# A change to a kernel

A Trainium2 kernel in Tile. Each change is traced through the code before it is run; then its result is given, and at the end why.

## The inputs

From the reference program:

~~~python
kernel_name = 'mk_xattn_seq_d4_seqx_r8_d3ba6f'
~~~

The reference program's inputs, by name, type and shape:

~~~text
x: float32 [32, 64, 256]
ctx_2048: float32 [32, 64, 256]
mask_1x1xSxS2_fc1: float32 [1, 1, 64, 64]
mask_Bx1xSxS2_ff1: float32 [32, 1, 64, 64]
mask_BxS2_bf1: bool [32, 64]
L0_xattn_ln1_s: float32 [256]
L0_xattn_ln1_b: float32 [256]
L0_xattn_w_qkv: float32 [256, 768]
L0_xattn_b_qkv: float32 [768]
L0_xattn_w_ao: float32 [256, 256]
L0_xattn_b_ao: float32 [256]
L0_xattn_ln2_s: float32 [256]
L0_xattn_ln2_b: float32 [256]
L0_xattn_w_q: float32 [256, 256]
L0_xattn_b_q: float32 [256]
L0_xattn_w_kv: float32 [256, 512]
L0_xattn_b_kv: float32 [512]
L0_xattn_w_co: float32 [256, 256]
L0_xattn_b_co: float32 [256]
L0_xattn_ln3_s: float32 [256]
L0_xattn_ln3_b: float32 [256]
L0_xattn_w1: float32 [256, 1024]
L0_xattn_b1: float32 [1024]
L0_xattn_w2: float32 [1024, 256]
L0_xattn_b2: float32 [256]
L1_xattn_ln1_w: float32 [256]
L1_xattn_ln1_b: float32 [256]
L1_xattn_ln2_w: float32 [256]
L1_xattn_ln2_b: float32 [256]
L1_xattn_maa_x: float32 [256]
L1_xattn_maa_w1: float32 [256, 160]
L1_xattn_maa_w2: float32 [5, 32, 256]
L1_xattn_maa_stack: float32 [1, 5, 256]
L1_xattn_time_decay: float32 [256]
L1_xattn_td_w1: float32 [256, 64]
L1_xattn_td_w2: float32 [64, 256]
L1_xattn_u: float32 [32, 8, 1]
L1_xattn_Wr: float32 [256, 256]
L1_xattn_Wk: float32 [256, 256]
L1_xattn_Wv: float32 [256, 256]
L1_xattn_Wg: float32 [256, 256]
L1_xattn_Wo: float32 [256, 256]
L1_xattn_gn_w: float32 [256]
L1_xattn_gn_b: float32 [256]
L1_xattn_ffn_maa_k: float32 [256]
L1_xattn_ffn_maa_r: float32 [256]
L1_xattn_Wfk: float32 [256, 256]
L1_xattn_Wfr: float32 [256, 256]
L1_xattn_Wfv: float32 [256, 256]
L2_xattn_ln1_scale: float32 [256]
L2_xattn_ln1_offset: float32 [256]
L2_xattn_wq1: float32 [256, 2048]
L2_xattn_bq1: float32 [2048]
L2_xattn_wk1: float32 [256, 2048]
L2_xattn_bk1: float32 [2048]
L2_xattn_wv1: float32 [256, 2048]
L2_xattn_bv1: float32 [2048]
L2_xattn_wo1: float32 [2048, 256]
L2_xattn_bo1: float32 [256]
L2_xattn_bias_k1: float32 [1, 1, 16, 128]
L2_xattn_bias_v1: float32 [1, 1, 16, 128]
L2_xattn_ln2_scale: float32 [256]
L2_xattn_ln2_offset: float32 [256]
L2_xattn_wq2: float32 [256, 2048]
L2_xattn_bq2: float32 [2048]
L2_xattn_wk2: float32 [256, 2048]
L2_xattn_bk2: float32 [2048]
L2_xattn_wv2: float32 [256, 2048]
L2_xattn_bv2: float32 [2048]
L2_xattn_wo2: float32 [2048, 256]
L2_xattn_bo2: float32 [256]
L2_xattn_bias_k2: float32 [1, 1, 16, 128]
L2_xattn_bias_v2: float32 [1, 1, 16, 128]
L2_xattn_ln_mlp_scale: float32 [256]
L2_xattn_ln_mlp_offset: float32 [256]
L2_xattn_w_fc1: float32 [256, 1024]
L2_xattn_b_fc1: float32 [1024]
L2_xattn_w_fc2: float32 [1024, 256]
L2_xattn_b_fc2: float32 [256]
L3_xattn_ln1_w: float32 [256]
L3_xattn_ln1_b: float32 [256]
L3_xattn_q_w: float32 [256, 256]
L3_xattn_q_b: float32 [256]
L3_xattn_k_w: float32 [256, 256]
L3_xattn_k_b: float32 [256]
L3_xattn_v_w: float32 [256, 256]
L3_xattn_v_b: float32 [256]
L3_xattn_cproj_w: float32 [256, 256]
L3_xattn_cproj_b: float32 [256]
L3_xattn_ln2_w: float32 [256]
L3_xattn_ln2_b: float32 [256]
L3_xattn_fc_w: float32 [256, 1024]
L3_xattn_fc_b: float32 [1024]
L3_xattn_proj_w: float32 [1024, 256]
L3_xattn_proj_b: float32 [256]
~~~

## The kernel

This version passes the check below.

~~~python
import math
from contextlib import ExitStack, contextmanager
import concourse.bass as bass
import concourse.tile as tile
from concourse import mybir
from concourse._compat import with_exitstack
F32 = mybir.dt.float32
U8 = mybir.dt.uint8
AF = mybir.ActivationFunctionType
ALU = mybir.AluOpType
AX = mybir.AxisListType
P = 128
B, S, D = 32, 64, 256
NT = B * S
G = 4
GT = NT // G
GB = B // G
NC = D // P
EPS = 1e-05
FMAX = 3.4028234663852886e38
WSLOT = 2048
C_ID, C_ONES, C_HB, C_HB8, C_SEL, C_GAT, C_M0, C_M1 = 0, 128, 256, 384, 512, 1536, 2560, 2561
C_N = 2562
VECS = [
    ("L0_xattn_ln1_s", 2), ("L0_xattn_ln1_b", 2), ("L0_xattn_b_qkv", 6), ("L0_xattn_b_ao", 2),
    ("L0_xattn_ln2_s", 2), ("L0_xattn_ln2_b", 2), ("L0_xattn_b_q", 2), ("L0_xattn_b_kv", 4),
    ("L0_xattn_b_co", 2), ("L0_xattn_ln3_s", 2), ("L0_xattn_ln3_b", 2), ("L0_xattn_b1", 8),
    ("L0_xattn_b2", 2),
    ("L1_xattn_ln1_w", 2), ("L1_xattn_ln1_b", 2), ("L1_xattn_ln2_w", 2), ("L1_xattn_ln2_b", 2),
    ("L1_xattn_maa_x", 2), ("L1_xattn_maa_stack", 10), ("L1_xattn_time_decay", 2),
    ("L1_xattn_u", 2), ("L1_xattn_gn_w", 2), ("L1_xattn_gn_b", 2), ("L1_xattn_ffn_maa_k", 2),
    ("L1_xattn_ffn_maa_r", 2),
    ("L2_xattn_ln1_scale", 2), ("L2_xattn_ln1_offset", 2), ("L2_xattn_bq1", 16),
    ("L2_xattn_bk1", 16), ("L2_xattn_bo1", 2), ("L2_xattn_bias_k1", 16), ("L2_xattn_bias_v1", 16),
    ("L2_xattn_ln2_scale", 2), ("L2_xattn_ln2_offset", 2), ("L2_xattn_bq2", 16),
    ("L2_xattn_bk2", 16), ("L2_xattn_bo2", 2), ("L2_xattn_bias_k2", 16), ("L2_xattn_bias_v2", 16),
    ("L2_xattn_ln_mlp_scale", 2), ("L2_xattn_ln_mlp_offset", 2), ("L2_xattn_b_fc1", 8),
    ("L2_xattn_b_fc2", 2),
    ("L3_xattn_ln1_w", 2), ("L3_xattn_ln1_b", 2), ("L3_xattn_q_b", 2), ("L3_xattn_k_b", 2),
    ("L3_xattn_v_b", 2), ("L3_xattn_cproj_b", 2), ("L3_xattn_ln2_w", 2), ("L3_xattn_ln2_b", 2),
    ("L3_xattn_fc_b", 8), ("L3_xattn_proj_b", 2),
]
VAT, _n = {}, 0
for _name, _c in VECS:
    VAT[_name] = _n
    _n += _c
NV = _n
L0A, L0B, L0C, L0D, L1A, L1B, L1C, L2A = 0, 1, 2, 3, 4, 5, 6, 7
L2F1, L2F2, L3A, L3B, L3C, NSLOT = 23, 24, 25, 26, 27, 28
@with_exitstack
def kernel_body(
    ctx: ExitStack,
    tc: tile.TileContext,
    xT: bass.AP,
    cT: bass.AP,
    s0: bass.AP,
    m_self: bass.AP,
    m_cross: bass.AP,
    m_key: bass.AP,
    vecs: bass.AP,
    vrow: bass.AP,
    wts: bass.AP,
    cst: bass.AP,
    out: bass.AP,
    upto: int = 4,
):
    nc = tc.nc
    V, A, PL, PE = nc.vector, nc.scalar, nc.gpsimd, nc.tensor
    cp = ctx.enter_context(tc.tile_pool(name="cp", bufs=1))
    xp = ctx.enter_context(tc.tile_pool(name="xp", bufs=1))
    wp = ctx.enter_context(tc.tile_pool(name="wp", bufs=5))
    lp = ctx.enter_context(tc.tile_pool(name="lp", bufs=2))
    psum = {}
    @contextmanager
    def psum_banks(single, double):
        n = f"{single}{len(psum)}"
        with (
            tc.tile_pool(name=f"b1_{n}", bufs=single, space=bass.MemoryType.PSUM) as psum[1],
            tc.tile_pool(name=f"b2_{n}", bufs=double, space=bass.MemoryType.PSUM) as psum[2],
        ):
            yield
    def bank(name):
        return psum[1].tile([P, 512], F32, tag="b1", name=name)
    def banks(name):
        return psum[2].tile([P, 2, 512], F32, tag="b2", name=name)
    ct = cp.tile([P, C_N], F32, name="ct")
    nc.sync.dma_start(ct[:, :C_SEL], cst[:, :C_SEL])
    nc.sync.dma_start(ct[:, C_SEL:], cst[:, C_SEL:])
    vt = cp.tile([P, NV], F32, name="vt")
    nc.sync.dma_start(vt, vecs)
    eps = cp.tile([P, 1], F32, name="eps")
    V.memset(eps, EPS)
    ident = ct[:, C_ID : C_ID + P]
    ones = ct[:, C_ONES : C_ONES + P]
    hb = ct[:, C_HB : C_HB + P]
    hb8 = ct[:, C_HB8 : C_HB8 + P]
    m0 = ct[:, C_M0 : C_M0 + 1]
    m1 = ct[:, C_M1 : C_M1 + 1]
    def vec(name, i=0):
        at = VAT[name] + i
        return vt[:, at : at + 1]
    xs, cs = [], []
    for g in range(G):
        xg = xp.tile([P, NC, GT], F32, name=f"x{g}")
        nc.sync.dma_start(xg, xT[:, g])
        xs.append(xg)
        if g == 0:
            w_first = wp.tile([P, WSLOT], F32, tag="w", name="w_first")
            nc.sync.dma_start(w_first, wts[L0A])
    for g in range(G):
        cg = xp.tile([P, NC, GT], F32, name=f"c{g}")
        nc.gpsimd.dma_start(cg, cT[:, g])
        cs.append(cg)
    def slot(i):
        if i == L0A:
            return w_first
        w = wp.tile([P, WSLOT], F32, tag="w", name=f"w{i}")
        nc.sync.dma_start(w, wts[i])
        return w
    def linear(ps, w, at, n, m, y, k=NC, cols=P):
        for kc in range(k):
            o = at + kc * n + m * P
            PE.matmul(ps, w[:, o : o + cols], y[:, kc, :], start=(kc == 0), stop=(kc == k - 1))
    def norm(xg, mat, wname, bname, pool, nm, shared=True, y=None):
        xc = pool.tile([P, NC, GT], F32, tag="n_xc", name=f"xc_{nm}")
        sq = pool.tile([P, NC, GT], F32, tag="n_sq", name=f"sq_{nm}")
        if y is None:
            y = pool.tile([P, NC, GT], F32, tag="n_y", name=f"y_{nm}")
        if shared:
            mp = bank(f"mp_{nm}")
            for c in range(NC):
                PE.matmul(mp, mat, xg[:, c, :], start=(c == 0), stop=(c == NC - 1))
            V.tensor_tensor(xc, xg, mp.unsqueeze(1).to_broadcast([P, NC, GT]), ALU.subtract)
            A.activation(sq, xc, AF.Square)
            vp = bank(f"vp_{nm}")
            for c in range(NC):
                PE.matmul(vp, mat, sq[:, c, :], start=(c == 0), stop=(c == NC - 1))
            rs = pool.tile([P, GT], F32, tag="n_rs", name=f"rs_{nm}")
            A.activation(rs, vp, AF.Sqrt, bias=eps)
            V.reciprocal(rs, rs)
            PL.tensor_tensor(y, xc, rs.unsqueeze(1).to_broadcast([P, NC, GT]), ALU.mult)
        else:
            mp = banks(f"mp_{nm}")
            for c in range(NC):
                PE.matmul(mp[:, c, :], mat, xg[:, c, :], start=True, stop=True)
            V.tensor_tensor(xc, xg, mp, ALU.subtract)
            A.activation(sq, xc, AF.Square)
            vp = banks(f"vp_{nm}")
            for c in range(NC):
                PE.matmul(vp[:, c, :], mat, sq[:, c, :], start=True, stop=True)
            A.activation(sq, vp, AF.Sqrt, bias=eps)
            V.reciprocal(sq, sq)
            PL.tensor_tensor(y, xc, sq, ALU.mult)
        for c in range(NC):
            V.tensor_scalar(y[:, c, :], y[:, c, :], vec(wname, c), vec(bname, c), ALU.mult, ALU.add)
        return y
    def softmax(s, src, n, keys, pool, nm, scale=1.0):
        mx = pool.tile([P, n], F32, tag="sm_mx", name=f"mx_{nm}")
        V.tensor_reduce(mx, src, AX.X, ALU.max)
        mb = mx
        if len(src.shape) == 4:
            mb = mx.rearrange("p (a b) -> p a b", a=src.shape[1])
        to = s
        if len(src.shape) == 4:
            to = s.rearrange("p (a b) k -> p a b k", a=src.shape[1])
        V.tensor_tensor(to, src, mb.unsqueeze(len(mb.shape)).to_broadcast(list(src.shape)), ALU.subtract)
        A.activation(s, s, AF.Exp, scale=scale)
        sm = pool.tile([P, n], F32, tag="sm_sum", name=f"sm_{nm}")
        V.tensor_reduce(sm, s, AX.X, ALU.add)
        V.reciprocal(sm, sm)
        return sm
    def interleave(parts, lag, most=2):
        parts, going, turn = list(parts), [], lag
        while parts or going:
            if parts and len(going) < most and (turn >= lag or not going):
                going.append(parts.pop(0))
                turn = 0
            turn += 1
            for p in list(going):
                if next(p, True):
                    going.remove(p)
    def transposed(p, pool, nm):
        tp = bank(f"tp_{nm}")
        for bp in range(4):
            PE.transpose(tp[:, bp * P : (bp + 1) * P], p[:, 2 * bp : 2 * bp + 2, :], ident)
        pt = pool.tile([P, 4, P], F32, tag="pt", name=f"pt_{nm}")
        A.copy(pt.rearrange("p a b -> p (a b)"), tp)
        return pt
    def attn16(g, yq, ykv, wq, wk, wv, bq, bk, bv, masked, pool, nm):
        qb = pool.tile([P, NC, GB, 2, S], F32, tag="qb", name=f"qb_{nm}")
        kT = pool.tile([P, NC, GT], F32, tag="kT", name=f"kT_{nm}")
        v = pool.tile([P, 4, D], F32, tag="v", name=f"v_{nm}")
        oT = pool.tile([P, NC, GT], F32, tag="oT", name=f"oT_{nm}")
        for c in range(NC):
            qp = bank(f"qp_{nm}_{c}")
            linear(qp, wq[0], wq[1], wq[2], wq[3] + c, yq)
            qv = qp.rearrange("p (b q) -> p b q", b=GB)
            V.tensor_scalar(qb[:, c, :, 0, :], qv, bq[c], m0, ALU.add, ALU.mult)
            V.tensor_scalar(qb[:, c, :, 1, :], qv, bq[c], m1, ALU.add, ALU.mult)
            kp = bank(f"kp_{nm}_{c}")
            linear(kp, wk[0], wk[1], wk[2], wk[3] + c, ykv)
            A.activation(kT[:, c, :], kp, AF.Identity, bias=bk[c])
            yield
        for h in range(2):
            vp = bank(f"vp_{nm}_{h}")
            for i in range(2):
                bp = 2 * h + i
                for kc in range(NC):
                    o = wv[1] + kc * wv[2] + wv[3] * P
                    PE.matmul(
                        vp[:, i * D : (i + 1) * D], ykv[:, kc, bp * P : (bp + 1) * P],
                        wv[0][:, o : o + D], start=(kc == 0), stop=(kc == NC - 1),
                    )
            A.copy(v[:, 2 * h : 2 * h + 2, :].rearrange("p a d -> p (a d)"), vp)
        yield
        def weights(pr):
            c, rows = pr // 4, slice(32 * (pr % 4), 32 * (pr % 4) + 32)
            sp = bank(f"sp_{nm}_{pr}")
            for b in range(GB):
                PE.matmul(
                    sp[:, b * S : (b + 1) * S], qb[rows, c, b, :, :],
                    kT[rows, c, b * S : (b + 1) * S], start=True, stop=True,
                )
            s = pool.tile([P, GB, S], F32, tag="s", name=f"s_{nm}_{pr}", bufs=6)
            masked(s, sp.rearrange("p (b k) -> p b k", b=GB))
            rc = softmax(s, s, GB, S, pool, f"{nm}_{pr}")
            PL.tensor_tensor(s, s, rc.unsqueeze(2).to_broadcast([P, GB, S]), ALU.mult)
            return s
        def gathered(pr, s, pv):
            rows = slice(32 * (pr % 4), 32 * (pr % 4) + 32)
            pt = transposed(s, pool, f"{nm}_{pr}")
            for b2 in range(2):
                half = slice(64 * b2, 64 * b2 + 64)
                for bp in range(4):
                    PE.matmul(
                        pv[rows, b2, bp * P : (bp + 1) * P], v[half, bp, 32 * pr : 32 * pr + 32],
                        pt[half, bp, :], start=True, stop=True,
                    )
        def own(c, pv):
            pvv = pv.rearrange("p a (b h q) -> p (a b) h q", h=2, q=S)
            t = pool.tile([P, GB, S], F32, tag="ot", name=f"ot_{nm}_{c}")
            V.tensor_scalar(t, pvv[:, :, 0, :], m0, bv[c], ALU.mult, ALU.add)
            ov = oT[:, c, :].rearrange("p (b a q) -> p b a q", a=2, q=S)
            for b2 in range(2):
                V.scalar_tensor_tensor(
                    ov[:, :, b2, :], pvv[:, 4 * b2 : 4 * b2 + 4, 1, :], m1,
                    t[:, 4 * b2 : 4 * b2 + 4, :], ALU.mult, ALU.add,
                )
        ahead = [weights(0), weights(1)]
        yield
        for pr in range(8):
            if pr + 2 < 8:
                ahead.append(weights(pr + 2))
            if pr % 4 == 0:
                pv = banks(f"pv_{nm}_{pr}")
            gathered(pr, ahead.pop(0), pv)
            if pr % 4 == 3:
                own(pr // 4, pv)
            yield
        return oT
    def add_linear(xg, w, at, n, y, k, bias, nm):
        for m in range(NC):
            ps = bank(f"al_{nm}_{m}")
            linear(ps, w, at, n, m, y, k)
            if bias is None:
                V.tensor_tensor(xg[:, m, :], ps, xg[:, m, :], ALU.add)
            else:
                V.scalar_tensor_tensor(xg[:, m, :], ps, bias[m], xg[:, m, :], ALU.add, ALU.add)
    def mlp(xg, y, w1, w2, b1, b2, func, pool, nm):
        h = pool.tile([P, 8, GT], F32, tag="hm", name=f"hm_{nm}", bufs=1)
        for m in range(8):
            ps = bank(f"h_{nm}_{m}")
            linear(ps, w1, 0, 1024, m, y)
            A.activation(h[:, m, :], ps, func, bias=vec(b1, m))
            if m % 2:
                yield
        add_linear(xg, w2, 0, D, h, 8, [vec(b2, 0), vec(b2, 1)], nm)
    def cols(name, at=0):
        return [vec(name, at), vec(name, at + 1)]
    with ExitStack() as st:
        st.enter_context(psum_banks(4, 2))
        kp0 = st.enter_context(tc.tile_pool(name="kp0", bufs=1))
        p0 = st.enter_context(tc.tile_pool(name="p0", bufs=2))
        ms = kp0.tile([P, S], F32, name="ms")
        mc = kp0.tile([P, B, S], F32, name="mc")
        for h in range(2):
            nc.scalar.dma_start(ms[64 * h : 64 * h + 64, :], m_self)
            nc.gpsimd.dma_start(mc[64 * h : 64 * h + 64, :, :], m_cross)
        ns = kp0.tile([P, S], F32, name="ns")
        V.tensor_scalar(ns, ms, 10000.0, -10000.0, ALU.mult, ALU.add)
        V.tensor_scalar_mul(ms, ms, 0.25)
        ncr = kp0.tile([P, B, S], F32, name="ncr")
        V.tensor_scalar(ncr, mc, 10000.0, -10000.0, ALU.mult, ALU.add)
        V.tensor_scalar_mul(mc, mc, 0.25)
        wa, wb, wc, wd = slot(L0A), slot(L0B), slot(L0C), slot(L0D)
        def layer0(g):
            xg = xs[g]
            def mask_self(s, sp):
                V.tensor_tensor(s, sp, ms.unsqueeze(1).to_broadcast([P, GB, S]), ALU.mult)
                PL.tensor_tensor(s, s, ns.unsqueeze(1).to_broadcast([P, GB, S]), ALU.add)
            def mask_cross(s, sp):
                V.tensor_tensor(s, sp, mc[:, g * GB : (g + 1) * GB, :], ALU.mult)
                PL.tensor_tensor(s, s, ncr[:, g * GB : (g + 1) * GB, :], ALU.add)
            y = norm(xg, ones, "L0_xattn_ln1_s", "L0_xattn_ln1_b", lp, f"a{g}")
            bn = "L0_xattn_b_qkv"
            o = yield from attn16(
                g, y, y, (wa, 0, 768, 0), (wa, 0, 768, 2), (wa, 0, 768, 4),
                cols(bn, 0), cols(bn, 2), cols(bn, 4), mask_self, p0, f"a{g}",
            )
            add_linear(xg, wa, 1536, D, o, NC, cols("L0_xattn_b_ao"), f"a{g}")
            yield
            y = norm(xg, ones, "L0_xattn_ln2_s", "L0_xattn_ln2_b", lp, f"b{g}")
            bn = "L0_xattn_b_kv"
            o = yield from attn16(
                g, y, cs[g], (wb, 0, D, 0), (wb, 512, 512, 0), (wb, 512, 512, 2),
                cols("L0_xattn_b_q"), cols(bn, 0), cols(bn, 2), mask_cross, p0, f"b{g}",
            )
            add_linear(xg, wb, 1536, D, o, NC, cols("L0_xattn_b_co"), f"b{g}")
            yield
            y = norm(xg, ones, "L0_xattn_ln3_s", "L0_xattn_ln3_b", lp, f"c{g}")
            yield from mlp(xg, y, wc, wd, "L0_xattn_b1", "L0_xattn_b2", AF.Gelu_apprx_tanh, p0, f"c{g}")
        interleave([layer0(g) for g in range(G)], 9)
    if upto < 2:
        for g in range(G):
            nc.sync.dma_start(out[:, g], xs[g])
        return
    def bt(ap):
        return ap.rearrange("p (b t) -> p b t", b=GB)
    def cbt(ap):
        return ap.rearrange("p c (b t) -> p (c b) t", b=GB)
    def shift(sx, xa, cg, t):
        sv, xv = cbt(sx), cbt(xa)
        PL.tensor_tensor(sv[:, :, 1:], xv[:, :, :-1], xv[:, :, 1:], ALU.subtract)
        PL.tensor_tensor(sv[:, :, 0:1], cbt(cg)[:, :, t : t + 1], xv[:, :, 0:1], ALU.subtract)
    with psum_banks(6, 1), tc.tile_pool(name="k1", bufs=1) as k1, tc.tile_pool(name="p1", bufs=2) as p1:
        s0t = k1.tile([P, NC, 8, B], F32, name="s0t")
        nc.scalar.dma_start(s0t, s0)
        wa, wb, wc = slot(L1A), slot(L1B), slot(L1C)
        def layer1(g):
            xg, cg = xs[g], cs[g]
            def big(tag, bufs=2):
                return p1.tile([P, NC, GT], F32, tag=tag, name=f"{tag}_{g}", bufs=bufs)
            xa = norm(xg, ones, "L1_xattn_ln1_w", "L1_xattn_ln1_b", lp, f"d{g}")
            sx = big("sx")
            shift(sx, xa, cg, 1)
            xx = big("xm", 4)
            for c in range(NC):
                V.scalar_tensor_tensor(
                    xx[:, c, :], sx[:, c, :], vec("L1_xattn_maa_x", c), xa[:, c, :], ALU.mult, ALU.add
                )
            t5 = p1.tile([P, GT], F32, tag="t5", name=f"t5_{g}")
            t5b = p1.tile([32, GT], F32, tag="t5b", name=f"t5b_{g}")
            ps = bank(f"t5p_{g}")
            linear(ps, wa, 0, 160, 0, xx)
            A.activation(t5, ps, AF.Tanh)
            ps = bank(f"t5bp_{g}")
            linear(ps[:32, :], wa, 0, 160, 1, xx, cols=32)
            A.activation(t5b, ps[:32, :], AF.Tanh)
            def mixed(f):
                xm = p1.tile([P, NC, GT], F32, tag="xm", name=f"xm_{g}_{f}", bufs=4)
                for c in range(NC):
                    mp = bank(f"mp_{g}_{f}_{c}")
                    if f < 4:
                        rows = slice(32 * f, 32 * f + 32)
                        PE.matmul(mp, wa[rows, 448 + c * P : 448 + (c + 1) * P], t5[rows, :], start=True, stop=True)
                    else:
                        PE.matmul(mp, wa[:32, 704 + c * P : 704 + (c + 1) * P], t5b, start=True, stop=True)
                    V.scalar_tensor_tensor(
                        xm[:, c, :], mp, vec("L1_xattn_maa_stack", 2 * f + c), sx[:, c, :], ALU.add, ALU.mult
                    )
                PL.tensor_tensor(xm, xm, xa, ALU.add)
                return xm
            yield
            xw = mixed(1)
            dw = p1.tile([64, GT], F32, tag="dw", name=f"dw_{g}")
            ps = bank(f"dwp_{g}")
            linear(ps[:64, :], wa, 320, 64, 0, xw, cols=64)
            A.activation(dw, ps[:64, :], AF.Tanh)
            ws = big("ws")
            PL.memset(cbt(ws)[:, :, 0:1], 0.0)
            for c in range(NC):
                ps = bank(f"wp_{g}_{c}")
                PE.matmul(ps, wa[:64, 960 + c * P : 960 + (c + 1) * P], dw, start=True, stop=True)
                e = p1.tile([P, GT], F32, tag="e", name=f"e_{g}_{c}", bufs=1)
                A.activation(e, ps, AF.Exp, bias=vec("L1_xattn_time_decay", c))
                A.activation(bt(ws[:, c, :])[:, :, 1:], bt(e)[:, :, :-1], AF.Exp, scale=-1.0)
            k, v, r, gt = big("k"), big("v"), big("r"), big("gt")
            yield
            xk = mixed(0)
            for c in range(NC):
                ps = bank(f"kp1_{g}_{c}")
                linear(ps, wb, 0, D, c, xk)
                A.copy(k[:, c, :], ps)
            yield
            xv = mixed(2)
            for c in range(NC):
                ps = bank(f"vp1_{g}_{c}")
                linear(ps, wb, 512, D, c, xv)
                A.copy(v[:, c, :], ps)
            yield
            xr = mixed(3)
            for c in range(NC):
                ps = bank(f"rp1_{g}_{c}")
                linear(ps, wb, 1024, D, c, xr)
                A.copy(r[:, c, :], ps)
            yield
            xgt = mixed(4)
            for c in range(NC):
                ps = bank(f"gp1_{g}_{c}")
                linear(ps, wb, 1536, D, c, xgt)
                A.activation(gt[:, c, :], ps, AF.Silu)
            yield
            def states(c, j):
                vj = bank(f"vj_{g}_{c}_{j}")
                PE.matmul(vj, ct[:, C_SEL + j * P : C_SEL + (j + 1) * P], v[:, c, :], start=True, stop=True)
                a = p1.tile([P, GT], F32, tag="a", name=f"a_{g}_{c}_{j}", bufs=6)
                PL.tensor_copy(bt(a)[:, :, 0:1], s0t[:, c, j, g * GB : (g + 1) * GB].unsqueeze(2))
                V.tensor_tensor(bt(a)[:, :, 1:], bt(vj)[:, :, :-1], bt(k[:, c, :])[:, :, :-1], ALU.mult)
                V.tensor_tensor_scan(a, ws[:, c, :], a, 0.0, ALU.mult, ALU.add)
                PL.tensor_tensor(a, a, r[:, c, :], ALU.mult)
                return a
            for c in range(NC):
                ahead = [states(c, 0), states(c, 1)]
                ruk = p1.tile([P, GT], F32, tag="ruk", name=f"ruk_{g}_{c}")
                V.scalar_tensor_tensor(ruk, r[:, c, :], vec("L1_xattn_u", c), k[:, c, :], ALU.mult, ALU.mult)
                yield
                op = bank(f"op_{g}_{c}")
                for j in range(8):
                    if j + 2 < 8:
                        ahead.append(states(c, j + 2))
                    PE.matmul(
                        op, ct[:, C_GAT + j * P : C_GAT + (j + 1) * P], ahead.pop(0),
                        start=(j == 0), stop=(j == 7),
                    )
                    yield
                bp = bank(f"bp_{g}_{c}")
                PE.matmul(bp, hb, ruk, start=True, stop=True)
                V.tensor_tensor(v[:, c, :], bp, v[:, c, :], ALU.mult)
                V.tensor_tensor(v[:, c, :], op, v[:, c, :], ALU.add)
            og = norm(v, hb8, "L1_xattn_gn_w", "L1_xattn_gn_b", lp, f"gn{g}", shared=False)
            PL.tensor_tensor(og, og, gt, ALU.mult)
            add_linear(xg, wc, 0, D, og, NC, None, f"d{g}")
            yield
            xa = norm(xg, ones, "L1_xattn_ln2_w", "L1_xattn_ln2_b", lp, f"e{g}")
            sx = big("sx")
            shift(sx, xa, cg, 0)
            xk, xr = big("xm", 4), big("xm", 4)
            for c in range(NC):
                V.scalar_tensor_tensor(
                    xk[:, c, :], sx[:, c, :], vec("L1_xattn_ffn_maa_k", c), xa[:, c, :], ALU.mult, ALU.add
                )
                V.scalar_tensor_tensor(
                    xr[:, c, :], sx[:, c, :], vec("L1_xattn_ffn_maa_r", c), xa[:, c, :], ALU.mult, ALU.add
                )
            yield
            kk, rr = big("k"), big("r")
            for c in range(NC):
                ps = bank(f"kk_{g}_{c}")
                linear(ps, wc, 512, D, c, xk)
                A.activation(kk[:, c, :], ps, AF.Relu)
                ps = bank(f"rr_{g}_{c}")
                linear(ps, wc, 1024, D, c, xr)
                A.activation(rr[:, c, :], ps, AF.Sigmoid)
            PL.tensor_tensor(kk, kk, kk, ALU.mult)
            for c in range(NC):
                ps = bank(f"kv_{g}_{c}")
                linear(ps, wc, 1536, D, c, kk)
                V.tensor_tensor(rr[:, c, :], ps, rr[:, c, :], ALU.mult)
            PL.tensor_tensor(xg, xg, rr, ALU.add)
        interleave([layer1(g) for g in range(G)], 16)
    if upto < 3:
        for g in range(G):
            nc.sync.dma_start(out[:, g], xs[g])
        return
    def bias_attn(a, qd, g, h, w, pool):
        nm = f"{a}{qd}{g}"
        wqk, wvo, vb = w(qd)
        v = pool.tile([P, 4, 512], F32, tag="v2", name=f"v2_{nm}")
        o = pool.tile([P, 4, GT], F32, tag="o2", name=f"o2_{nm}")
        def values(bp):
            ps = bank(f"v2p_{nm}_{bp}")
            for kc in range(NC):
                PE.matmul(
                    ps, cs[g][:, kc, bp * P : (bp + 1) * P], wvo[:, 512 * kc : 512 * kc + 512],
                    start=(kc == 0), stop=(kc == NC - 1),
                )
            V.tensor_tensor(v[:, bp, :], ps, vb, ALU.add)
        def weights(pp):
            q = pool.tile([P, 2, GT], F32, tag="q2", name=f"q2_{nm}_{pp}")
            k = pool.tile([P, 2, GB, S + 1], F32, tag="k2", name=f"k2_{nm}_{pp}")
            for h2 in range(2):
                hd = 4 * qd + 2 * pp + h2
                ps = bank(f"q2p_{nm}_{pp}_{h2}")
                linear(ps, wqk, 0, 512, 2 * pp + h2, h)
                A.activation(q[:, h2, :], ps, AF.Identity, bias=vec(f"L2_xattn_bq{a}", hd))
                ps = bank(f"k2p_{nm}_{pp}_{h2}")
                linear(ps, wqk, 1024, 512, 2 * pp + h2, cs[g])
                V.tensor_scalar_add(k[:, h2, :, :S], bt(ps), vec(f"L2_xattn_bk{a}", hd))
                PL.tensor_copy(
                    k[:, h2, :, S : S + 1],
                    vec(f"L2_xattn_bias_k{a}", hd).unsqueeze(1).to_broadcast([P, GB, 1]),
                )
            sp = banks(f"s2p_{nm}_{pp}")
            for b in range(GB):
                for h2 in range(2):
                    PE.matmul(
                        sp[64 * h2 : 64 * h2 + 64, b // 4, (b % 4) * (S + 1) : (b % 4 + 1) * (S + 1)],
                        q[:, h2, b * S : (b + 1) * S], k[:, h2, b, :], start=True, stop=True,
                    )
            s = pool.tile([P, GB, S + 1], F32, tag="s2", name=f"s2_{nm}_{pp}")
            src = sp[:, :, : 4 * (S + 1)].rearrange("p a (b k) -> p a b k", k=S + 1)
            rc = softmax(s, src, GB, S + 1, pool, f"{nm}_{pp}", scale=1.0 / math.sqrt(128.0))
            pn = pool.tile([P, GB, S], F32, tag="pn", name=f"pn_{nm}_{pp}", bufs=3)
            PL.tensor_tensor(pn, s[:, :, :S], rc.unsqueeze(2).to_broadcast([P, GB, S]), ALU.mult)
            return pn
        def gathered(pp, pn):
            pt = transposed(pn, pool, f"{nm}_{pp}")
            pv = [bank(f"pv2_{nm}_{pp}_{b2}") for b2 in range(2)]
            for h2 in range(2):
                hc = slice((2 * pp + h2) * P, (2 * pp + h2 + 1) * P)
                for bp in range(4):
                    for b2 in range(2):
                        half = slice(64 * b2, 64 * b2 + 64)
                        at = h2 * 256 + bp * S
                        PE.matmul(
                            pv[b2][:, at : at + S], v[half, bp, hc], pt[half, bp, h2 * S : (h2 + 1) * S],
                            start=True, stop=True,
                        )
            for h2 in range(2):
                hd = 4 * qd + 2 * pp + h2
                ov = o[:, 2 * pp + h2, :].rearrange("p (b a q) -> p b a q", a=2, q=S)
                bv = vec(f"L2_xattn_bias_v{a}", hd)
                src = [t[:, h2 * 256 : h2 * 256 + 256].rearrange("p (b q) -> p b q", q=S) for t in pv]
                A.activation(ov[:, :, 0, :], src[0], AF.Identity, bias=bv)
                V.tensor_scalar_add(ov[:, :, 1, :], src[1], bv)
        w0 = weights(0)
        yield
        values(0)
        values(1)
        yield
        w1 = weights(1)
        yield
        values(2)
        values(3)
        gathered(0, w0)
        yield
        gathered(1, w1)
        yield
        bo = cols(f"L2_xattn_bo{a}") if qd == 0 else None
        add_linear(xs[g], wvo, 1024, D, o, 4, bo, f"o2{nm}")
    for a in (1, 2):
        with psum_banks(4, 2), tc.tile_pool(name=f"k2{a}", bufs=1) as k2, tc.tile_pool(name=f"p2{a}", bufs=2) as p2:
            hs = []
            for g in range(G):
                h = k2.tile([P, NC, GT], F32, name=f"h{a}{g}")
                norm(xs[g], ones, f"L2_xattn_ln{a}_scale", f"L2_xattn_ln{a}_offset", lp, f"f{a}{g}", y=h)
                hs.append(h)
            loaded = {}
            def w(qd):
                if qd not in loaded:
                    wqk = slot(L2A + 8 * (a - 1) + 2 * qd)
                    wvo = slot(L2A + 8 * (a - 1) + 2 * qd + 1)
                    at = slice(512 * qd, 512 * qd + 512)
                    vb = p2.tile([P, 512], F32, tag="vb", name=f"vb_{a}_{qd}")
                    vs = p2.tile([P, 512], F32, tag="vs", name=f"vs_{a}_{qd}")
                    nc.sync.dma_start(vb, vrow[a - 1, 0:1, at].to_broadcast([P, 512]))
                    nc.sync.dma_start(vs, vrow[a - 1, 1:2, at].to_broadcast([P, 512]))
                    PL.tensor_tensor(vb, vb, vs, ALU.subtract)
                    loaded[qd] = wqk, wvo, vb
                return loaded[qd]
            interleave([bias_attn(a, qd, g, hs[g], w, p2) for qd in range(4) for g in range(G)], 3)
    with psum_banks(4, 2), tc.tile_pool(name="p2m", bufs=2) as p2:
        wa, wb = slot(L2F1), slot(L2F2)
        for g in range(G):
            y = norm(xs[g], ones, "L2_xattn_ln_mlp_scale", "L2_xattn_ln_mlp_offset", lp, f"h{g}")
            for _ in mlp(xs[g], y, wa, wb, "L2_xattn_b_fc1", "L2_xattn_b_fc2", AF.Gelu, p2, f"h{g}"):
                pass
    if upto < 4:
        for g in range(G):
            nc.sync.dma_start(out[:, g], xs[g])
        return
    with psum_banks(4, 2), tc.tile_pool(name="k3", bufs=1) as k3, tc.tile_pool(name="p3", bufs=2) as p3:
        mu = k3.tile([P, NT], U8, name="mu")
        nc.scalar.dma_start(mu, m_key.to_broadcast([P, NT]))
        mk = k3.tile([P, B, S], F32, name="mk")
        V.tensor_scalar(mk.rearrange("p b k -> p (b k)"), mu, 1.0, FMAX, ALU.subtract, ALU.mult)
        wa, wb, wc = slot(L3A), slot(L3B), slot(L3C)
        def layer3(g):
            xg = xs[g]
            def mask_keys(s, sp):
                V.scalar_tensor_tensor(s, sp, 0.25, mk[:, g * GB : (g + 1) * GB, :], ALU.mult, ALU.add)
            y = norm(xg, ones, "L3_xattn_ln1_w", "L3_xattn_ln1_b", lp, f"i{g}")
            o = yield from attn16(
                g, y, cs[g], (wa, 0, D, 0), (wa, 512, D, 0), (wa, 1024, D, 0),
                cols("L3_xattn_q_b"), cols("L3_xattn_k_b"), cols("L3_xattn_v_b"), mask_keys, p3, f"i{g}",
            )
            add_linear(xg, wa, 1536, D, o, NC, cols("L3_xattn_cproj_b"), f"i{g}")
            yield
            y = norm(xg, ones, "L3_xattn_ln2_w", "L3_xattn_ln2_b", lp, f"j{g}")
            yield from mlp(xg, y, wb, wc, "L3_xattn_fc_b", "L3_xattn_proj_b", AF.Gelu_apprx_tanh, p3, f"j{g}")
            nc.sync.dma_start(out[:, g], xg)
        interleave([layer3(g) for g in range(G)], 8)
def _constants():
    import numpy as np
    c = np.zeros((P, C_N), np.float32)
    i = np.arange(P)
    head = i // 8
    same = head[:, None] == head[None, :]
    c[:, C_ID : C_ID + P] = np.eye(P)
    c[:, C_ONES : C_ONES + P] = 1.0 / D
    c[:, C_HB : C_HB + P] = same
    c[:, C_HB8 : C_HB8 + P] = same / 8.0
    for j in range(8):
        sel = same & ((i % 8) == j)[:, None]
        c[:, C_SEL + j * P : C_SEL + (j + 1) * P] = sel
        c[:, C_GAT + j * P : C_GAT + (j + 1) * P] = sel.T
    c[:, C_M0] = (i // 16) % 2 == 0
    c[:, C_M1] = (i // 16) % 2 == 1
    return c
def _layout(inputs):
    import numpy as np
    f = {k: np.asarray(v) for k, v in inputs.items()}
    def rows(w):
        return w.reshape(-1, P, w.shape[1]).transpose(1, 0, 2).reshape(P, -1)
    def tall(w):
        return np.concatenate([w, np.zeros((P - w.shape[0], w.shape[1]), w.dtype)], 0)
    def slot(*parts):
        w = np.concatenate(parts, 1)
        return np.concatenate([w, np.zeros((P, WSLOT - w.shape[1]), w.dtype)], 1)
    l0 = {k[9:]: v for k, v in f.items() if k.startswith("L0_xattn_")}
    l1 = {k[9:]: v for k, v in f.items() if k.startswith("L1_xattn_")}
    l2 = {k[9:]: v for k, v in f.items() if k.startswith("L2_xattn_")}
    l3 = {k[9:]: v for k, v in f.items() if k.startswith("L3_xattn_")}
    w2 = l1["maa_w2"]
    slots = [
        slot(rows(l0["w_qkv"]), rows(l0["w_ao"])),
        slot(rows(l0["w_q"]), rows(l0["w_kv"]), rows(l0["w_co"])),
        slot(rows(l0["w1"])),
        slot(rows(l0["w2"])),
        slot(rows(l1["maa_w1"]), rows(l1["td_w1"]), w2[:4].reshape(P, D), tall(w2[4]), tall(l1["td_w2"])),
        slot(*(rows(l1[n].T) for n in ("Wk", "Wv", "Wr", "Wg"))),
        slot(*(rows(l1[n].T) for n in ("Wo", "Wfk", "Wfr", "Wfv"))),
    ]
    for a in "12":
        for q in range(4):
            at = slice(512 * q, 512 * q + 512)
            slots.append(slot(rows(l2["wq" + a][:, at]), rows(l2["wk" + a][:, at])))
            slots.append(slot(rows(l2["wv" + a][:, at]), rows(l2["wo" + a][at])))
    slots += [
        slot(rows(l2["w_fc1"])),
        slot(rows(l2["w_fc2"])),
        slot(*(rows(l3[n]) for n in ("q_w", "k_w", "v_w", "cproj_w"))),
        slot(rows(l3["fc_w"])),
        slot(rows(l3["proj_w"])),
    ]
    def feature_major(x):
        return x.reshape(G, GT, NC, P).transpose(3, 0, 2, 1)
    ctx = f["ctx_2048"]
    arrays = {
        "xT": feature_major(f["x"]),
        "cT": feature_major(ctx),
        "s0": ctx[:, 2:10].reshape(B, NC, P, 8).transpose(2, 1, 3, 0),
        "m_self": f["mask_1x1xSxS2_fc1"].reshape(S, S),
        "m_cross": f["mask_Bx1xSxS2_ff1"].reshape(B, S, S).transpose(1, 0, 2),
        "m_key": np.ascontiguousarray(f["mask_BxS2_bf1"]).view(np.uint8).reshape(1, NT),
        "vecs": np.concatenate([f[n].reshape(-1, P).T for n, _ in VECS], 1),
        "vrow": np.stack([np.stack([l2[f"b{v}"].reshape(-1), l2[f"bias_v{a}"].reshape(-1)]) for a, v in (("1", "v1"), ("2", "v2"))]),
        "wts": np.stack(slots),
        "cst": _constants(),
    }
    return {k: np.ascontiguousarray(v) for k, v in arrays.items()}
def build(arrays, upto=4):
    import concourse.bacc as bacc
    nc = bacc.Bacc("TRN2", target_bir_lowering=False, num_devices=1)
    args = [
        nc.dram_tensor(f"in_{n}", a.shape, mybir.dt.from_np(a.dtype), kind="ExternalInput").ap()
        for n, a in arrays.items()
    ]
    args.append(nc.dram_tensor("out_0", (P, G, NC, GT), F32, kind="ExternalOutput").ap())
    with tile.TileContext(nc) as tc:
        kernel_body(tc, *args, upto=upto)
    return nc
def kernel(**inputs):
    from concourse.bass_utils import run_bass_kernel_spmd
    arrays = _layout(inputs)
    nc = build(arrays)
    r = run_bass_kernel_spmd(nc, [{f"in_{n}": a for n, a in arrays.items()}], core_ids=[0])
    got = r.results[0]["out_0"]
    return got.transpose(1, 3, 2, 0).reshape(B, S, D)
~~~

## The check

Each version is built for the chip and then run in the instruction-level simulator with its race detector on. The run must end, and the outputs must be finite and agree with the reference within bounds. A version can fail by a data race, a semaphore race, a deadlock, NaN or inf, wrong values, a read of memory that it has not written, or a refusal by the build. The simulator fills memory that was never written with NaN and refuses most reads of bytes that still belong to an earlier tile. Tile gives a tile its slot at its first write; tiles of one tag take their slots in the order in which the code first writes them, while other ready work may be reordered; a deadlock over slots is found when the kernel is built.

## Change 1, to the kernel above

~~~diff
--- before.py
+++ after.py
@@ -62,7 +62,6 @@
     wts: bass.AP,
     cst: bass.AP,
     out: bass.AP,
-    upto: int = 4,
 ):
     nc = tc.nc
     V, A, PL, PE = nc.vector, nc.scalar, nc.gpsimd, nc.tensor
@@ -186,7 +185,7 @@
         pt = pool.tile([P, 4, P], F32, tag="pt", name=f"pt_{nm}")
         A.copy(pt.rearrange("p a b -> p (a b)"), tp)
         return pt
-    def attn16(g, yq, ykv, wq, wk, wv, bq, bk, bv, masked, pool, nm):
+    def attn16(yq, ykv, wq, wk, wv, bq, bk, bv, masked, pool, nm):
         qb = pool.tile([P, NC, GB, 2, S], F32, tag="qb", name=f"qb_{nm}")
         kT = pool.tile([P, NC, GT], F32, tag="kT", name=f"kT_{nm}")
         v = pool.tile([P, 4, D], F32, tag="v", name=f"v_{nm}")
@@ -266,8 +265,8 @@
                 V.tensor_tensor(xg[:, m, :], ps, xg[:, m, :], ALU.add)
             else:
                 V.scalar_tensor_tensor(xg[:, m, :], ps, bias[m], xg[:, m, :], ALU.add, ALU.add)
-    def mlp(xg, y, w1, w2, b1, b2, func, pool, nm):
-        h = pool.tile([P, 8, GT], F32, tag="hm", name=f"hm_{nm}", bufs=1)
+    def mlp(xg, y, w1, w2, b1, b2, func, pool, nm, bufs=1):
+        h = pool.tile([P, 8, GT], F32, tag="hm", name=f"hm_{nm}", bufs=bufs)
         for m in range(8):
             ps = bank(f"h_{nm}_{m}")
             linear(ps, w1, 0, 1024, m, y)
@@ -304,7 +303,7 @@
             y = norm(xg, ones, "L0_xattn_ln1_s", "L0_xattn_ln1_b", lp, f"a{g}")
             bn = "L0_xattn_b_qkv"
             o = yield from attn16(
-                g, y, y, (wa, 0, 768, 0), (wa, 0, 768, 2), (wa, 0, 768, 4),
+                y, y, (wa, 0, 768, 0), (wa, 0, 768, 2), (wa, 0, 768, 4),
                 cols(bn, 0), cols(bn, 2), cols(bn, 4), mask_self, p0, f"a{g}",
             )
             add_linear(xg, wa, 1536, D, o, NC, cols("L0_xattn_b_ao"), f"a{g}")
@@ -312,7 +311,7 @@
             y = norm(xg, ones, "L0_xattn_ln2_s", "L0_xattn_ln2_b", lp, f"b{g}")
             bn = "L0_xattn_b_kv"
             o = yield from attn16(
-                g, y, cs[g], (wb, 0, D, 0), (wb, 512, 512, 0), (wb, 512, 512, 2),
+                y, cs[g], (wb, 0, D, 0), (wb, 512, 512, 0), (wb, 512, 512, 2),
                 cols("L0_xattn_b_q"), cols(bn, 0), cols(bn, 2), mask_cross, p0, f"b{g}",
             )
             add_linear(xg, wb, 1536, D, o, NC, cols("L0_xattn_b_co"), f"b{g}")
@@ -320,10 +319,6 @@
             y = norm(xg, ones, "L0_xattn_ln3_s", "L0_xattn_ln3_b", lp, f"c{g}")
             yield from mlp(xg, y, wc, wd, "L0_xattn_b1", "L0_xattn_b2", AF.Gelu_apprx_tanh, p0, f"c{g}")
         interleave([layer0(g) for g in range(G)], 9)
-    if upto < 2:
-        for g in range(G):
-            nc.sync.dma_start(out[:, g], xs[g])
-        return
     def bt(ap):
         return ap.rearrange("p (b t) -> p b t", b=GB)
     def cbt(ap):
@@ -468,10 +463,6 @@
                 V.tensor_tensor(rr[:, c, :], ps, rr[:, c, :], ALU.mult)
             PL.tensor_tensor(xg, xg, rr, ALU.add)
         interleave([layer1(g) for g in range(G)], 16)
-    if upto < 3:
-        for g in range(G):
-            nc.sync.dma_start(out[:, g], xs[g])
-        return
     def bias_attn(a, qd, g, h, w, pool):
         nm = f"{a}{qd}{g}"
         wqk, wvo, vb = w(qd)
@@ -571,14 +562,11 @@
             interleave([bias_attn(a, qd, g, hs[g], w, p2) for qd in range(4) for g in range(G)], 3)
     with psum_banks(4, 2), tc.tile_pool(name="p2m", bufs=2) as p2:
         wa, wb = slot(L2F1), slot(L2F2)
-        for g in range(G):
+        def mixing(g):
             y = norm(xs[g], ones, "L2_xattn_ln_mlp_scale", "L2_xattn_ln_mlp_offset", lp, f"h{g}")
-            for _ in mlp(xs[g], y, wa, wb, "L2_xattn_b_fc1", "L2_xattn_b_fc2", AF.Gelu, p2, f"h{g}"):
-                pass
-    if upto < 4:
-        for g in range(G):
-            nc.sync.dma_start(out[:, g], xs[g])
-        return
+            yield
+            yield from mlp(xs[g], y, wa, wb, "L2_xattn_b_fc1", "L2_xattn_b_fc2", AF.Gelu, p2, f"h{g}", 2)
+        interleave([mixing(g) for g in range(G)], 2)
     with psum_banks(4, 2), tc.tile_pool(name="k3", bufs=1) as k3, tc.tile_pool(name="p3", bufs=2) as p3:
         mu = k3.tile([P, NT], U8, name="mu")
         nc.scalar.dma_start(mu, m_key.to_broadcast([P, NT]))
@@ -591,7 +579,7 @@
                 V.scalar_tensor_tensor(s, sp, 0.25, mk[:, g * GB : (g + 1) * GB, :], ALU.mult, ALU.add)
             y = norm(xg, ones, "L3_xattn_ln1_w", "L3_xattn_ln1_b", lp, f"i{g}")
             o = yield from attn16(
-                g, y, cs[g], (wa, 0, D, 0), (wa, 512, D, 0), (wa, 1024, D, 0),
+                y, cs[g], (wa, 0, D, 0), (wa, 512, D, 0), (wa, 1024, D, 0),
                 cols("L3_xattn_q_b"), cols("L3_xattn_k_b"), cols("L3_xattn_v_b"), mask_keys, p3, f"i{g}",
             )
             add_linear(xg, wa, 1536, D, o, NC, cols("L3_xattn_cproj_b"), f"i{g}")
@@ -669,7 +657,7 @@
         "cst": _constants(),
     }
     return {k: np.ascontiguousarray(v) for k, v in arrays.items()}
-def build(arrays, upto=4):
+def build(arrays):
     import concourse.bacc as bacc
     nc = bacc.Bacc("TRN2", target_bir_lowering=False, num_devices=1)
     args = [
@@ -678,7 +666,7 @@
     ]
     args.append(nc.dram_tensor("out_0", (P, G, NC, GT), F32, kind="ExternalOutput").ap())
     with tile.TileContext(nc) as tc:
-        kernel_body(tc, *args, upto=upto)
+        kernel_body(tc, *args)
     return nc
 def kernel(**inputs):
     from concourse.bass_utils import run_bass_kernel_spmd
~~~

### Trace

1. The hunks in order.
   - `kernel_body` loses the parameter `upto`; no buffer is touched.
   - `attn16` loses its first parameter `g`; three call sites lose the matching argument.
   - `mlp` gains `bufs=1` as its last parameter and passes it to tag `hm`, shape [P, 8, GT].
   - The three `if upto < n` early exits go, with their stores to `out`.
   - The layer 2 MLP loop becomes the generator `mixing(g)`, run by `interleave(..., 2)` with `hm` at 2 slots in pool `p2m`.
   - `build` loses `upto` and its pass-through.

2. Is `upto` or `g` still read anywhere? The three `if upto` tests are removed, and `build` now calls `kernel_body(tc, *args)`. `kernel` calls `build(arrays)`. Inside `attn16` the names are `yq, ykv, wq, wk, wv, bq, bk, bv, masked, pool, nm`; its body uses `c`, `h`, `pr`, `b`, `b2`, `bp`, and no bare `g`. `mask_self` and `mask_cross` take `g` from `layer0`. Removed names have no remaining reader.

3. Positional arguments of `attn16`: layer 0 self passes `y, y`, three tuples, three `cols`, `mask_self, p0, f"a{g}"`, which is 11 for 11 parameters. The cross call and the layer 3 call also count 11. The shift by one is consistent everywhere.

4. The removed blocks: with `upto=4` none of the tests was true, so no instruction and no wait disappears. The remaining store is `nc.sync.dma_start(out[:, g], xg)` in `layer3`, run for all four `g`.

5. `mlp` calls: layers 0 and 3 give nine arguments, so `hm` keeps one slot there. `mixing` gives a tenth, 2. All `hm` tiles in `p2m` ask for the same count of 2, so no tag has conflicting counts.

6. Space in `p2m`: GT = 2048/4 = 512, and one `hm` tile is 8 × 512 × 4 = 16384 bytes per partition; two are 32768. Persistent pools: `cp` holds 2562 × 4 = 10248 plus `vt` and `eps`. Summing `VECS`: layer 0 gives 38, layer 1 gives 32, and layer 2 gives 4 + 32 + 2 + 32 = 70 for the first attention, 70 for the second less no term, then 4 + 8 + 2 = 14, so 154; layer 3 gives 24. NV = 248, 992 bytes. `xp`: eight tiles of 4096 = 32768. `wp`: 5 × 8192 = 40960. `lp`: `n_xc`, `n_sq`, `n_y` at 4096 and `n_rs` at 2048, doubled, 28672. The total before `p2m` is about 113.7 KB; with 32768 it is about 146.4 KB, against about 208 KiB usable in the Trainium skill's SBUF page. Far from the limit.

7. Is the pool of the preceding stage still taking space? `k2{a}` and `p2{a}` close at the end of each pass of the `for a` loop, before `p2m` opens. Other phases carry larger pools at their own time, so `p2m` is not the peak.

8. Run `interleave` with lag 2, most 2. Turn starts at 2: g0 enters, turn 0 then 1, g0 does its norm and yields. Next trip: turn 1 < 2 and `going` is not empty, so no entry; turn 2; g0 runs `mlp` m = 0, 1 and yields. Third trip: g1 enters, turn 1; g0 does m = 2, 3, g1 its norm. Fourth: g0 m = 4, 5; g1 m = 0, 1. Fifth: `going` has 2, so none enters; g0 m = 6, 7, g1 m = 2, 3. Sixth: g0 resumes after the m = 7 yield, does `add_linear` and ends; g1 m = 4, 5. Does removal keep `next(p, True)` right? `yield` gives None, which is falsy, and exhaustion gives True, so only finished generators are removed.

9. The seventh trip: turn is 4 or more and one generator is left, so g2 enters and writes its norm; g1 does m = 6, 7. Eighth: g1 does `add_linear`; g2 does m = 0, 1, the first write of the third `hm`. The list order has g1 before g2, and g0's `hm` was last read in trip 6. Slot 0 is therefore released by code already written when `hm` of g2 asks for it.
   The last group, g3, enters after g1 leaves, in trip 9, and writes `hm` in trip 10. Its slot is g1's, last read in trip 8. No cycle there.

10. The `lp` tags at 2 slots: does a third `n_y` arrive while two are live? `n_y` of g0 is read through m = 7 in trip 5. g1 writes its own in trip 3. g2 writes in trip 7, after g0's last reader. g3 writes in trip 9; g1's last read of `y` was m = 7 in trip 7. `n_xc`, `n_sq` and `n_rs` end within `norm`. Two slots suffice at each point.

11. PSUM: `psum_banks(4, 2)` takes at most 4 single banks and 2 × 2, eight in all; `mixing` calls `bank` only. Each `bank` tile is filled by one start-to-stop group of matmuls and read by the next `activation` or `scalar_tensor_tensor`. `mp` and `vp` of `norm` likewise finish before the generator yields, so no bank stays open across a yield, and interleaved groups own separate tiles.

12. Late binding: `mixing` reads `wa, wb`, which the layer 3 block reassigns to `slot(L3A)`, `slot(L3B)`. Could a generator see the new values? `interleave([mixing(g) ...], 2)` runs to exhaustion before that `with` begins, so they still hold L2F1 and L2F2. `g` is a parameter. Weight slots: L2F1 and L2F2 are two of five tiles, and the layer 3 loads come later in the code; their displaced tiles are earlier ones with readers already written.

13. Values: `xs[g]` is read by `norm` and updated by `add_linear` of the same group, and no group touches another group's `xs[g]`. The split `yield` moves no read before its write. `layer1`'s and layer 2's `xs` are complete in code order, and Tile orders the dependences.

14. Nothing found blocks or alters the result. The riskiest new access is the third `hm` in slot 0 while g1 is in flight; `going.remove(p)` after g0's `add_linear`, with `len(going) < most`, closes it. The forecast is a pass.

Verdict before the run: it passes the check (chance of passing: 96 in 100).

### Result

The version passed the check.

## Why change 1 passed

A near version deadlocked:

~~~text
DeadlockException: Deadlock detected!
Tile hm_h1_10746 (needed by I-10750, InstActivation from kernel.py::273) is waiting for a slot of tag 'hm' of pool 'p2m' (bufs=1); all of that tag's slots are held by hm_h0_10704.
Tile al_h0_0_10771 (needed by I-10772, InstMatmult from kernel.py::122) is waiting for a slot of tag 'b1' of pool 'b1_42' (bufs=4); all of that tag's slots are held by h_h1_0_10747, h_h1_1_10751, h_h1_2_10763, h_h1_3_10767.
If the tiles on a line above must be live at the same time, raise bufs= for their tag or give some of them another tag.
  line 674, in kernel: nc = build(arrays)
  line 668, in build: with tile.TileContext(nc) as tc:
~~~

From that version to this one:

~~~diff
--- before.py
+++ after.py
@@ -266,6 +266,6 @@
             else:
                 V.scalar_tensor_tensor(xg[:, m, :], ps, bias[m], xg[:, m, :], ALU.add, ALU.add)
-    def mlp(xg, y, w1, w2, b1, b2, func, pool, nm):
-        h = pool.tile([P, 8, GT], F32, tag="hm", name=f"hm_{nm}", bufs=1)
+    def mlp(xg, y, w1, w2, b1, b2, func, pool, nm, bufs=1):
+        h = pool.tile([P, 8, GT], F32, tag="hm", name=f"hm_{nm}", bufs=bufs)
         for m in range(8):
             ps = bank(f"h_{nm}_{m}")
@@ -566,5 +566,5 @@
             y = norm(xs[g], ones, "L2_xattn_ln_mlp_scale", "L2_xattn_ln_mlp_offset", lp, f"h{g}")
             yield
-            yield from mlp(xs[g], y, wa, wb, "L2_xattn_b_fc1", "L2_xattn_b_fc2", AF.Gelu, p2, f"h{g}")
+            yield from mlp(xs[g], y, wa, wb, "L2_xattn_b_fc1", "L2_xattn_b_fc2", AF.Gelu, p2, f"h{g}", 2)
         interleave([mixing(g) for g in range(G)], 2)
     with psum_banks(4, 2), tc.tile_pool(name="k3", bufs=1) as k3, tc.tile_pool(name="p3", bufs=2) as p3:
~~~

The place most likely to break is tag `hm` in pool `p2m`. `interleave([mixing(g) for g in range(G)], 2)` keeps up to two groups going (`most=2`). By hand, g1 writes its first `hm` columns in trip 4, when g0 has just done m = 4 and 5, still has m = 6 and 7 to write, and reads its own `hm` in `add_linear` only in trip 6. In code order two `hm` tiles therefore overlap, and the final argument `2`, passed on as `bufs=bufs`, gives each a slot. g2 first writes `hm` in trip 8, after g0's last read; g3 in trip 10, after g1's last read in trip 8.

The near version left `bufs=1`, and its message shows the cycle. `hm_h1` waits for the slot held by `hm_h0`. Until it gets it, the activations that would empty `h_h1_0` to `h_h1_3` cannot run, and those four tiles, coded in trips 4 and 5, hold all four `b1` banks. `al_h0_0`, from the `add_linear` whose reads would free `hm_h0`, waits for one of those banks.

The slot counts come from the code and the waits from the message. The deciding rule, that tiles of a tag share its `bufs` slots, is Tile's.

The trace in hindsight. The forecast was right. Steps 8 and 9 decided it: the trips recount as written, and the third and fourth `hm` tiles find slots already released in code order. Neither step says outright that g0 and g1 need two slots at once, which is what the near run shows.

Step 6 is false in "layer 3 gives 24" and "NV = 248, 992 bytes". Layer 3 sums to 4 + 6 + 2 + 4 + 8 + 2 = 26, so NV = 38 + 32 + 154 + 26 = 250, or 1000 bytes; the total stays far below the limit. Step 2 is false where it says that `mask_self` takes `g` from `layer0`: it reads `ms` and `ns` and no `g`, and only `mask_cross` uses `g`; the conclusion of the step does not change.

The pass settles the doubts over slots, space and the dropped arguments for the build and simulator. A run on a chip is not run.

To carry over. When a serial loop over groups becomes an interleaved one, count for each pool tag how many tiles are live between first write and last access, read or write, and check that a group waiting for a slot cannot hold every PSUM bank that the slot's owner needs to finish.
